# A change to a kernel

A Trainium2 kernel in Tile for eight cores. Each change is traced through the code before it is run; then its result is given, and at the end why.

## The inputs

From the reference program:

~~~python
kernel_name = 'mk_recurrent_d1_jaxref_r8_0c49fc'
~~~

The reference program's inputs, by name, type and shape, before any split over the cores:

~~~text
L0_attn_x: bfloat16 [2, 512, 512]
L0_attn_wq_a: bfloat16 [192, 512]
L0_attn_q_norm_w: bfloat16 [192]
L0_attn_wq_b: bfloat16 [6144, 192]
L0_attn_wkv_a: bfloat16 [128, 512]
L0_attn_kv_norm_w: bfloat16 [64]
L0_attn_wkv_b: bfloat16 [8192, 64]
L0_attn_wo: bfloat16 [512, 4096]
L0_ffn_W_base: bfloat16 [512, 512]
L0_ffn_b_base: bfloat16 [512]
L0_ffn_W_router: bfloat16 [8, 512]
L0_ffn_lora_A: bfloat16 [8, 16, 512]
L0_ffn_lora_B: bfloat16 [8, 512, 16]
~~~

## The kernel

This version passes the check below. Parts that the changes do not touch are left out, as marked.

~~~python
import random
import ml_dtypes
import numpy as np
from concourse import bass, mybir
from concourse.libnrt import (TRN2_NUM_CORES_PER_NODE, PhysicalAddress, get_dma_mask_from_physical,
                              logical_to_physical_core_id)
BF = mybir.dt.bfloat16
F32 = mybir.dt.float32
ALU = mybir.AluOpType
ACTF = mybir.ActivationFunctionType
AX = mybir.AxisListType
NEG = -1.0e30
SCALE = float(192.0 ** -0.5)
def input_shard_spec():
    g = ("core_b", "hbm")
    h = ("core_b", "hbm", "core_a")
    return {
        "L0_attn_x": ("core_a", g, None),
        "L0_attn_wq_b": (h, None),
        "L0_attn_wkv_b": (h, None),
        "L0_attn_wo": (None, h),
    }
def xfer(mask, dpa, sem, src, dst):
    return bass.RemoteDMATransfer(dma_engine_mask=mask, srcs=[src],
                                  dsts=[bass.Dst(dst, rid=dpa.rid, pnc=dpa.pnc, write_sem=sem)])
def consts():
    bf = ml_dtypes.bfloat16
    freqs = (1.0 / 10000.0 ** (np.arange(0, 64, 2, dtype=np.float32) / 64)).astype(np.float32)
    ang = np.outer(np.arange(512, dtype=np.float32), freqs).astype(np.float32)
    cos, sin = np.cos(ang), np.sin(ang)
    cosT = np.tile(np.repeat(cos.T, 2, 0), (2, 1))
    sinT = np.tile(np.stack([-sin.T, sin.T], 1).reshape(64, 512), (2, 1))
    rope_k = np.concatenate([np.repeat(cos, 2, 1), -sin, sin], 1).reshape(512, 128).astype(bf)
    return np.concatenate([cosT, sinT], 1).astype(bf), rope_k
class Plan:
    HOP = {"PE": 0.20, "ACT": 0.16, "DVE": 0.16, "POOL": 0.12, "X": 0.0, "OUT": 0.0}
    GATED = ("PE", "ACT", "DVE")
    def __init__(self, free, slots):
        self.free, self.slots, self.tasks = dict(free), dict(slots), []
    def buf(self, tag):
        return {"tag": tag, "users": [], "tile": None, "held": False}
    def add(self, engines, rank, deps, fn, bufs=(), lag=0.0, hold=0.0, gate=False):
        t = {"eng": list(engines.items()), "rank": rank, "deps": [d for d in deps if d is not None], "fn": fn, "bufs": bufs, "lag": lag, "hold": hold,
             "n": len(self.tasks), "gate": gate, "end": None, "by": None}
        for b in bufs:
            b["users"].append(t)
        self.tasks.append(t)
        return t
    def at(self, time):
        return {"end": time, "by": "X", "lag": 0.0, "n": None}
    def prepare(self):
        tasks = self.tasks
        self.deps = [[d["n"] for d in t["deps"] if d["n"] is not None] for t in tasks]
        self.base = [max([d["end"] for d in t["deps"] if d["n"] is None], default=0.0) for t in tasks]
# ... lines 55 to 58 left out
        bufs = []
# ... lines 60 to 63 left out
        self.bufs = bufs
        index = {id(b): k for k, b in enumerate(bufs)}
        self.tb = [[index[id(b)] for b in t["bufs"]] for t in tasks]
# ... lines 67 to 159 left out
def kernel(tc, ins, outs):
    nc = tc.nc
    NODE = TRN2_NUM_CORES_PER_NODE
    POOL = mybir.EngineType.Pool
# ... lines 164 to 166 left out
    wo, W_base, b_base = ins["L0_attn_wo"], ins["L0_ffn_W_base"], ins["L0_ffn_b_base"]
    W_router, lora_A, lora_B = ins["L0_ffn_W_router"], ins["L0_ffn_lora_A"], ins["L0_ffn_lora_B"]
# ... lines 169 to 172 left out
    with tc.sbuf_pool(name="sb", bufs=1) as sb, tc.sbuf_pool(name="wk", bufs=3) as wk, \
            tc.psum_pool(name="ps", bufs=2) as ps:
        T = lambda shape, dt, name: sb.tile(shape, dt, name=name)
        xs = T([128, 512], BF, "xs")
        wqa = T([96, 2, 512], BF, "wqa")
        wkva = T([128, 512], BF, "wkva")
        wla = T([128, 512], BF, "wla")
        wr = T([8, 512], BF, "wr")
        ropek = T([128, 128], BF, "ropek")
        kvw = T([128, 64], BF, "kvw")
        qnw_b = T([96, 2], BF, "qnw_b")
        mask = T([128, 128], BF, "mask")
        wkvs = T([128, 4, 2, 64], BF, "wkvs")
        wnope = T([128, 4, 192], BF, "wnope")
        wpe = T([128, 2, 192], BF, "wpe")
        rope = T([128, 1024], BF, "rope")
        won = T([128, 4, 512], BF, "won")
        wb = T([128, 4, 512], BF, "wb")
        lb = T([128, 4, 8, 16], BF, "lb")
        bB = T([128, 512], BF, "bB")
        nc.sync.dma_start(out=xs[:], in_=x[:, :])
        nc.sync.dma_start(out=wqa[:], in_=wq_a[:, :].rearrange("(k p) d -> p k d", p=96))
        nc.sync.dma_start(out=wkva[:], in_=wkv_a[:, :])
        pid = nc.sync.partition_id()
        tokblk = nc.sync.snap((pid % 4) * 128)
        nc.sync.dma_start(out=ropek[:], in_=ropek_d[bass.ds(tokblk, 128), :])
        nc.sync.dma_start(out=kvw[:], in_=kv_norm_w[:].partition_broadcast(128))
        nc.sync.dma_start(out=wla[:], in_=lora_A[:, :, :].rearrange("e r d -> (e r) d"))
        nc.sync.dma_start(out=wr[:], in_=W_router[:, :])
        nc.sync.dma_start(out=wkvs[:], in_=wkv_b[:, :].rearrange("(h d) c -> d h c", d=128).rearrange("d (h two) c -> d h two c", two=2))
        wqv = wq_b[:, :].rearrange("(h d) r -> d h r", d=192)
        nc.sync.dma_start(out=wnope[:], in_=wqv[0:128])
        nc.sync.dma_start(out=qnw_b[:], in_=q_norm_w[:].rearrange("(k p) -> p k", p=96))
        wqp = wq_b[:, :].rearrange("(p two d) r -> two d p r", two=2, d=192)
        nc.sync.dma_start(out=wpe[0:64], in_=wqp[0, 128:192])
        nc.sync.dma_start(out=wpe[64:128], in_=wqp[1, 128:192])
        nc.sync.dma_start(out=rope[:], in_=rope_d[:, :])
        def late_loads():
            nc.vector.memset(won[0:1, 0, 0:1], 0.0)
            nc.sync.dma_start(out=won[:], in_=wo[:, :].rearrange("(n p) v -> p n v", p=128))
        def ffn_loads():
            nc.scalar.copy(wb[0:1, 0, 0:1], ones[0:1, 0:1])
            nc.scalar.copy(lb[0:1, :, 0, 0:1], ones[0:1, 0:4].unsqueeze(2))
            nc.scalar.copy(bB[0:1, 0:1], ones[0:1, 0:1])
            nc.sync.dma_start(out=wb[:], in_=W_base[:, :].rearrange("(n p) d -> p n d", p=128))
            for n in range(4):
                nc.sync.dma_start(out=lb[:, n], in_=lora_B[:, n * 128:(n + 1) * 128, :].rearrange("e o r -> o e r"))
            nc.sync.dma_start(out=bB[:], in_=b_base[:].partition_broadcast(128))
        cosT, sinT = rope[:, 0:512], rope[:, 512:1024]
        wkn = lambda h: wkvs[:, h, 0, :]
        wv = lambda h: wkvs[:, h, 1, :]
        ones = T([128, 128], BF, "ones")
        ident = T([128, 128], BF, "ident")
        mhalf = T([128, 2], F32, "mhalf")
        tri = T([128, 128], BF, "tri")
        QTs = T([96, 2, 128], BF, "QTs")
# ... lines 229 to 231 left out
        nc.vector.memset(KCs[:, 192:194], 1.0)
        with tc.manual_schedule(engines={POOL}):
            nc.gpsimd.memset(ones[:], 1.0)
            nc.gpsimd.affine_select(ident[:], ones[:], pattern=[[-1, 128]], base=0, channel_multiplier=1,
                                    compare_op=ALU.is_equal, fill=0.0)
            nc.gpsimd.memset(mhalf[:], -0.5)
            nc.gpsimd.affine_select(tri[:], ones[:], pattern=[[1, 128]], base=0, channel_multiplier=-1,
                                    compare_op=ALU.is_ge, fill=0.0)
        QTa = T([96, 4, 2, 128], BF, "QTa")
        KCa = T([128, 4, 194], BF, "KCa")
        gxr = T([128, 4, 2, 128], BF, "gxr")
        W1b = T([96, 2, 2, 256], BF, "W1b")
        wvob = T([128, 2, 512], BF, "wvob")
        rec = [T([128, 4, 128], BF, f"rec{i}") for i in range(4)]
        fin = [T([128, 2, 512], BF, f"fin{i}") for i in range(4)]
        with tc.manual_schedule(engines={POOL}):
            nc.gpsimd.memset(mask[:], 0.0)
            nc.gpsimd.affine_select(mask[:], mask[:], pattern=[[-1, 128]], base=0, channel_multiplier=1,
                                    compare_op=ALU.is_ge, fill=NEG)
        def F(shape, dt):
            return ps.tile(shape, dt, name="F", tag="F", bufs=1)
        def S():
            return ps.tile([128, 512], F32, name="S", tag="S", bufs=4)
        sems_n = 13
        cc_cm = tc.collective(replica_groups=[list(range(8))],
                              shared_outs=[QTa[:], KCa[:], gxr[:], W1b[:], wvob[:]] + [r[:] for r in rec] + [f[:] for f in fin], sems=sems_n)
        with cc_cm as cc:
            sQ, sK, sG = cc.sems[0:3]
            srec, sfin = cc.sems[3:7], cc.sems[7:11]
            sW, sV = cc.sems[11:13]
            def arms():
                for arm in tc.SwitchCoreId([POOL], n=512):
                    me = arm.logical % 8
                    base = arm.logical - me
                    phys = lambda r: logical_to_physical_core_id((base + r) % NODE, arm.node_id_4, trn_type="TRN2")
                    yield arm, me, phys
            def to_group(sem, src, dst):
                for arm, me, phys in arms():
                    cc.remote_dma_fused([xfer(0xF << (4 * d), PhysicalAddress.from_phys(phys(me - me % 4 + d)), sem.sem,
                                              src(d), dst(me % 4)) for d in range(4)])
            def to_partner(sem, src, dst):
                for arm, me, phys in arms():
                    mate = phys((me + 4) % 8)
                    full = get_dma_mask_from_physical(phys(me), mate)
                    bits = [k for k in range(16) if (full >> k) & 1][:8]
                    assert len(bits) == 8
                    cc.remote_dma_fused([xfer(sum(1 << k for k in bits), PhysicalAddress.from_phys(mate), sem.sem, src, dst)])
            st = T([128, 6], F32, "st")
            mv = T([128, 2], F32, "mv")
            nmean = T([128, 1], F32, "nmean")
            ve = T([128, 1], F32, "ve")
            eps = T([128, 1], F32, "eps")
            rstd = T([128, 1], F32, "rstd")
            xc = T([128, 512], BF, "xc")
            xT = T([128, 4, 128], BF, "xT")
            xcT = T([128, 4, 128], BF, "xcT")
            wc = [T([128, 320], BF, f"wc{k}") for k in range(4)]
            wcl = T([128, 4, 136], BF, "wcl")
            jq = T([128, 192], BF, "jq")
            ss = T([128, 2], F32, "ss")
            kt = T([128, 64], BF, "kt")
            t1 = T([128, 64], F32, "t1")
            t2 = T([128, 32, 2], F32, "t2")
            rr = T([128, 2], F32, "rr")
            qn = T([128, 192], BF, "qn")
# ... lines 297 to 300 left out
            def absorb_k():
                pa = S()
                for k in range(2):
                    for h in range(4):
                        nc.tensor.matmul(pa[0:96, k * 256 + h * 64:k * 256 + h * 64 + 64], lhsT=wnope[:, h, k * 96:(k + 1) * 96],
                                         rhs=wkn(h), start=True, stop=True)
                return pa
            def absorb_pe():
                pb = ps.tile([128, 2, 2, 128], F32, name="PT", tag="PT", bufs=1)
                for k in range(2):
                    for p in range(2):
                        nc.tensor.matmul(pb[0:96, k, p, :], lhsT=wpe[:, p, k * 96:(k + 1) * 96], rhs=ident[:], start=True, stop=True)
                return pb
            def put_k(pa):
                for k in range(2):
                    nc.vector.tensor_scalar(W1[:, k, :, 0:128], pa[0:96, k * 256:k * 256 + 256].rearrange("p (a b) -> p a b", a=2),
                                            qnw[:, k:k + 1], None, op0=ALU.mult)
            def put_pe(k, pb):
                nc.scalar.mul(W1[:, k, :, 128:256], pb[0:96, k], qnw[:, k:k + 1])
            with tc.manual_schedule(engines={mybir.EngineType.PE, mybir.EngineType.Activation, mybir.EngineType.DVE, POOL}):
                pw_ = ps.tile([128, 256], F32, name="O", tag="O", bufs=2)
# ... lines 322 to 326 left out
                nc.vector.tensor_scalar(ve[:], mv[:, 1:2], 1e-5, None, op0=ALU.add)
                nc.gpsimd.tensor_tensor(rstd[:], ve[:], mhalf[:, 0:1], op=ALU.pow)
                nc.vector.tensor_scalar(nmean[:], mv[:, 0:1], -1.0, None, op0=ALU.mult)
                nc.vector.tensor_scalar(eps[:], ve[:], 1e-6, None, op0=ALU.mult)
                def fill(n, cols=256):
                    for _ in range(n):
                        nc.tensor.matmul(pw_[:, 0:cols], lhsT=wrm[:, 0:128], rhs=wrm[:, 0:cols], start=True, stop=True)
                pts = [ps.tile([128, 320], BF, name="S", tag="S", bufs=4) for k in range(4)]
                for group in (rows[0:2], rows[2:3]):
                    for k in range(4):
                        for src, c0, n in group:
                            nc.tensor.transpose(pts[k][:, c0:c0 + n], src[:, k * 128:(k + 1) * 128], ident[0:n, 0:n])
                px = F([128, 4, 128], BF)
                for k in range(4):
                    nc.tensor.transpose(px[:, k, :], xc[:, k * 128:(k + 1) * 128], ident[:])
                for k in range(4):
                    if k % 2:
                        nc.scalar.copy(wc[k][:], pts[k][:])
                    else:
                        nc.vector.tensor_copy(wc[k][:], pts[k][:])
                nc.vector.tensor_copy(xcT[:], px[:])
                fill(2)
                pr, pv = S()[:, 0:192], S()[:, 0:128]
                for k in range(4):
                    nc.tensor.matmul(pr, lhsT=xcT[:, k, :], rhs=wc[k][:, 0:192], start=(k == 0), stop=(k == 3))
                for k in range(4):
                    nc.tensor.matmul(pv, lhsT=xcT[:, k, :], rhs=wc[k][:, 192:320], start=(k == 0), stop=(k == 3))
                ptl = ps.tile([128, 4, 136], BF, name="PT", tag="PT", bufs=1)
                for k in range(4):
                    nc.tensor.transpose(ptl[:, k, 0:128], wla[:, k * 128:(k + 1) * 128], ident[:])
                    nc.tensor.transpose(ptl[:, k, 128:136], wr[:, k * 128:(k + 1) * 128], ident[0:8, 0:8])
                fill(4)
                nc.scalar.activation(jq[:], pr, ACTF.Square, scale=float(192 ** -0.5), accum_out=ss[:, 0:1])
                nc.scalar.activation(jq[:, 0:64], pv[:, 0:64], ACTF.Square, scale=0.125, accum_out=ss[:, 1:2])
                for k in range(2):
                    nc.vector.tensor_scalar(rr[:, k:k + 1], ss[:, k:k + 1], eps[:], None, op0=ALU.add)
                    nc.gpsimd.tensor_tensor(rr[:, k:k + 1], rr[:, k:k + 1], mhalf[:, 0:1], op=ALU.pow)
                pe = pv[:, 64:128].rearrange("p (i two) -> p two i", two=2)
                nc.vector.scalar_tensor_tensor(t1[:], pv[:, 64:128], rstd[:], ropek[:, 0:64], op0=ALU.mult, op1=ALU.mult)
                nc.vector.scalar_tensor_tensor(t2[:, :, 0], pe[:, 1, :], rstd[:], ropek[:, 64:96], op0=ALU.mult, op1=ALU.mult)
                nc.vector.scalar_tensor_tensor(t2[:, :, 1], pe[:, 0, :], rstd[:], ropek[:, 96:128], op0=ALU.mult, op1=ALU.mult)
                nc.vector.tensor_scalar(qn[:], pr, rr[:, 0:1], None, op0=ALU.mult)
                nc.vector.scalar_tensor_tensor(KCs[:, 128:192], pv[:, 0:64], rr[:, 1:2], kvw[:], op0=ALU.mult, op1=ALU.mult)
# ... lines 370 to 401 left out
                PEC = 0.000513
                def ptile(b, shape, dt):
                    b["tile"] = ps.tile(shape, dt, name=b["tag"], tag=b["tag"], bufs={"S": 4, "PT": 1, "O": 2, "F": 1}[b["tag"]])
                    return b["tile"]
                def engine(e):
                    return {"DVE": nc.vector, "POOL": nc.gpsimd}[e]
                def copy(e, out, in_):
                    nc.scalar.copy(out, in_) if e == "ACT" else engine(e).tensor_copy(out, in_)
                xQ, xK = g.at(11.65), g.at(11.65)
                cc.wait_inc(sQ, 8, acquire=[QTa[:]])
                cc.wait_inc(sK, 8, acquire=[KCa[:]])
                t_k = g.add({"DVE": 0.78}, -100, [], lambda e: put_k(pa))
                g.add({"ACT": 0.6}, -97, [], lambda e: ffn_loads())
                t_w = g.add({"POOL": 1.0}, -98, [t_k],
                            lambda e: (to_partner(sW, W1[:].rearrange("p a b c -> p (a b c)"), W1b[:].rearrange("p a b c -> p (a b c)")),
                                       cc.wait_inc(sW, 8, acquire=[W1b[:]])), lag=1.8)
                wvo = T([128, 2, 512], BF, "wvo")
                wots = [T([128, 2, 512], BF, f"wot{p}") for p in range(2)]
                tv = []
                for p in range(2):
                    bt, bw = g.buf("PT"), g.buf("F")
                    def wo_t(e, p=p, bt=bt):
                        pt = ptile(bt, [128, 2, 512], BF)
                        for q in range(2):
                            for n in range(4):
                                h = 2 * p + q
                                nc.tensor.transpose(pt[:, q, n * 128:(n + 1) * 128], won[:, n, h * 128:(h + 1) * 128], ident[:])
                    def wo_m(e, p=p, bw=bw):
                        pw = ptile(bw, [128, 512], F32)
                        for q in range(2):
                            nc.tensor.matmul(pw[q * 64:(q + 1) * 64, :], lhsT=wv(2 * p + q), rhs=wots[p][:, q, :], start=True, stop=True)
                    a = g.add({"PE": 0.53}, 1.15 + p, [g.at(13.2)], wo_t, bufs=[bt])
                    b = g.add({"DVE": 0.6, "ACT": 0.904}, 1.16 + p, [a], lambda e, p=p, bt=bt: copy(e, wots[p][:], bt["tile"][:]), bufs=[bt])
                    c = g.add({"PE": 0.75}, 2.5 + p, [b], wo_m, bufs=[bw])
                    tv.append(g.add({"DVE": 0.6, "ACT": 0.478}, 2.6 + p, [c], lambda e, p=p, bw=bw: copy(e, wvo[:, p, :], bw["tile"][:]), bufs=[bw]))
                t_v = g.add({"POOL": 1.0}, 5, tv + [t_w],
                            lambda e: (to_partner(sV, wvo[:].rearrange("p a b -> p (a b)"), wvob[:].rearrange("p a b -> p (a b)")),
                                       cc.wait_inc(sV, 8, acquire=[wvob[:]])), lag=1.8)
                qT = [T([128, 2, 512], BF, f"qT{p}") for p in range(4)]
                q_ready = {}
                def query(p, rank, src):
                    parts = {}
                    for o in (1, 0):
                        b = g.buf("S")
                        def mm(e, o=o, b=b):
                            dst = ptile(b, [128, 512], F32)
                            for k in range(2):
                                nc.tensor.matmul(dst[:].rearrange("p (a b) -> p a b", a=4),
                                                 lhsT=(W1 if p < 2 else W1b)[:, k, p % 2, o * 128:(o + 1) * 128],
                                                 rhs=QTa[:, :, k, :], start=(k == 0), stop=(k == 1))
                        parts[o] = (g.add({"PE": 1024 * PEC}, rank + 0.01 * (o or 3), src, mm, bufs=[b]), b)
                    yb, ys, ty, tz = (T([128, 512], BF, f"{n}{p}") for n in ("yb", "ys", "ty", "tz"))
                    by = parts[1][1]
                    cy = g.add({"ACT": 0.478, "DVE": 0.6}, rank + 0.1, [parts[1][0]], lambda e: copy(e, yb[:], by["tile"][:]), bufs=[by])
                    sh = g.add({"DVE": 0.335}, rank + 0.1, [cy], lambda e: nc.vector.stream_shuffle(
                        ys[:].bitcast(mybir.dt.int32), yb[:].bitcast(mybir.dt.int32), [k ^ 1 for k in range(32)]))
                    ry = g.add({"DVE": 0.335}, rank + 0.11, [cy], lambda e: nc.vector.tensor_tensor(ty[:], yb[:], cosT, op=ALU.mult))
                    rz = g.add({"DVE": 0.335}, rank + 0.12, [sh], lambda e: nc.vector.tensor_tensor(tz[:], ys[:], sinT, op=ALU.mult))
                    bx = parts[0][1]
                    for q in range(2):
                        lo, hi = q * 64, q * 64 + 64
                        cx = g.add({"ACT": 0.478, "DVE": 0.6}, rank + 0.2 + 0.01 * q, [parts[0][0]],
                                   lambda e, q=q, lo=lo, hi=hi: copy(e, qT[p][0:64, q, :], bx["tile"][lo:hi, :]), bufs=[bx])
                        ad = g.add({"DVE": 0.335}, rank + 0.2 + 0.01 * q, [ry, rz],
                                   lambda e, q=q, lo=lo, hi=hi: engine(e).tensor_tensor(qT[p][64:128, q, :], ty[lo:hi, :], tz[lo:hi, :], op=ALU.add))
                        q_ready[2 * p + q] = [cx, ad]
                part = [T([128, 512], BF, f"part{i}") for i in range(4)]
                sec = T([128, 4, 128], BF, "sec")
                gx = T([128, 4, 2, 128], BF, "gx")
                pv_done, pos = {}, {}
                state = {"rank": 0.0}
                def unit(i, heads):
                    r = state["rank"]
                    state["rank"] += 1.0
                    nb, n = i + 1, len(heads)
                    nk = nb * 128
                    bs, bt = g.buf("S"), g.buf("PT")
                    nm = T([128, n], F32, f"nm{i}_{heads[0]}")
                    P = wk.tile([128, n, nk], BF, name="P", bufs=5)
                    PT = wk.tile([128, n, nb, 128], BF, name="PTs", bufs=4)
                    def f_s(e):
                        s = ptile(bs, [128, 512], F32)
                        for a, h in enumerate(heads):
                            o = a * nk
                            nc.tensor.matmul(s[:, o:o + nk].rearrange("p (a b) -> p a b", a=nb), lhsT=qT[h // 2][:, h % 2, i * 128:(i + 1) * 128],
                                             rhs=KCa[:, 0:nb, 0:128], start=True, stop=False)
                            nc.tensor.matmul(s[:, o + i * 128:o + nk], lhsT=ident[:], rhs=mask[:], start=False, stop=True)
                    def f_max(e):
                        nc.vector.tensor_reduce(nm[:], bs["tile"][:, 0:n * nk].rearrange("p (a b) -> p a b", a=n), axis=AX.X, op=ALU.max, negate=True)
                    def f_exp(e):
                        for a in range(n):
                            nc.scalar.activation(P[:, a, :], bs["tile"][:, a * nk:(a + 1) * nk], ACTF.Exp, bias=nm[:, a:a + 1], scale=1.0)
                    def f_t(e):
                        pt = ptile(bt, [128, n, nb, 128], BF)
                        for a in range(n):
                            for t in range(nb):
                                nc.tensor.transpose(pt[:, a, t, :], P[:, a, t * 128:(t + 1) * 128], ident[:])
                    def f_pv(e):
                        for a, h in enumerate(heads):
                            if pos[i, h // 4]["tile"] is None:
                                ptile(pos[i, h // 4], [128, 4, 65], F32)
                            O = pos[i, h // 4]["tile"]
                            for t in range(nb):
                                nc.tensor.matmul(O[:, h % 4, :], lhsT=PT[:, a, t, :], rhs=KCa[:, t, 128:193], start=(t == 0), stop=(t == i))
                    need = sum((q_ready[h] for h in heads), []) + [xK]
                    a1 = g.add({"PE": n * (nk + 128) * PEC}, r + 0.5, need, f_s, bufs=[bs])
                    a2 = g.add({"DVE": n * nk / 960 + 0.07}, r + 0.4, [a1], f_max, bufs=[bs])
                    a3 = g.add({"ACT": n * (nk * 0.000833 + 0.146)}, r + 0.3, [a2], f_exp, bufs=[bs])
                    a4 = g.add({"PE": n * nk * PEC}, r + 0.2, [a3], f_t, bufs=[bt])
                    a5 = g.add({"DVE": n * nk * 0.00052 + 0.07, "ACT": n * nk * 0.000833 + 0.055}, r + 0.1, [a4],
                               lambda e: copy(e, PT[:], bt["tile"][:]), bufs=[bt])
                    grp = heads[0] // 4
                    if (i, grp) not in pos:
                        pos[i, grp] = g.buf("O")
                    a6 = g.add({"PE": n * nb * 65 * PEC}, r, [a5], f_pv, bufs=[pos[i, grp]])
                    pv_done.setdefault((i, grp), []).append(a6)
                    return r
                def unit_t(i, heads):
# ... lines 520 to 523 left out
                    PT = wk.tile([128, nb, n, 128], BF, name=f"PX{n}", bufs=4)
# ... lines 525 to 529 left out
                        def f_s(e, ts=ts, bs=bs):
                            s = ptile(bs, [128, 512], F32)
                            for a, t in enumerate(ts):
                                for c in range(0, n, 2):
                                    o = (a * n + c) * 128
                                    dst = s[:, o:o + 256].rearrange("p (a b) -> p a b", a=2)
                                    nc.tensor.matmul(dst, lhsT=KCa[:, t, 0:128], rhs=qT[heads[c] // 2][:, :, i * 128:(i + 1) * 128],
                                                     start=True, stop=True)
                        def f_exp(e, ts=ts, bs=bs):
                            m = len(ts) * n * 128
                            nc.scalar.activation(PT[:, ts[0]:ts[-1] + 1].rearrange("p a b c -> p (a b c)"), bs["tile"][:, 0:m], ACTF.Exp)
# ... lines 541 to 543 left out
                    def f_cut(e):
                        if e == "DVE":
                            nc.vector.tensor_tensor(PT[:, i], PT[:, i], tri[:].unsqueeze(1).to_broadcast([128, n, 128]), op=ALU.mult)
                        else:
                            nc.gpsimd.affine_select(PT[:, i], PT[:, i], pattern=[[0, n], [1, 128]], base=0, channel_multiplier=-1,
                                                    compare_op=ALU.is_ge, fill=0.0)
                    done.append(g.add({"DVE": n * 128 * 0.00052 + 0.07, "POOL": n * 128 * 0.00186}, r + 0.2, [done[-1]], f_cut))
                    def f_pv(e):
                        for a, h in enumerate(heads):
                            if pos[i, h // 4]["tile"] is None:
                                ptile(pos[i, h // 4], [128, 4, 65], F32)
                            O = pos[i, h // 4]["tile"]
                            for t in range(nb):
                                nc.tensor.matmul(O[:, h % 4, :], lhsT=PT[:, t, a, :], rhs=KCa[:, t, 128:193], start=(t == 0), stop=(t == i))
# ... lines 558 to 563 left out
                RI = T([128, 4, 2, 4], F32, "RI")
# ... lines 565 to 577 left out
                    def test(e):
                        ri = RI[:, lo:lo + len(blocks)].rearrange("p a b c -> p (a b c)")
                        nc.vector.tensor_scalar(cl[:], ri, 1e-30, 1e30, op0=ALU.max, op1=ALU.min)
                        nc.vector.scalar_tensor_tensor(cl[:], cl[:], 1.0, ri, op0=ALU.mult, op1=ALU.is_equal, accum_out=goodb[:])
                    a = g.add({"DVE": 0.45}, r, sum((normed[i] for i in blocks), []), test)
                    a = g.add({"PE": 0.1}, r, [a], lambda e: nc.tensor.matmul(ptile(b, [128, 512], F32)[0:1, 0:1], lhsT=goodb[:], rhs=ones[:, 0:1],
                                                                          start=True, stop=True), bufs=[b])
                    a = g.add({"DVE": 0.1}, r, [a], lambda e: nc.vector.tensor_copy(flag[:], b["tile"][0:1, 0:1]), bufs=[b])
                    return g.add({"PE": 0.1}, r, [a] + [parted[i] for i in blocks] + [t_v], lambda e: fallback(blocks, flag), bufs=[bf_], hold=0.5, gate=True)
                def fallback(blocks, flag):
                    v = nc.values_load(flag[0:1, 0:1], engines=[mybir.EngineType.PE, mybir.EngineType.Activation, mybir.EngineType.DVE])
                    f = lambda shape, dt: ps.tile(shape, dt, name="F", tag="F", bufs=1)
# ... lines 590 to 617 left out
                def finish_block(i, r):
                    oT = T([128, 4, 128], BF, f"oT{i}")
                    es = []
                    for grp in range(2):
# ... lines 622 to 624 left out
                        def norm(e, bo=bo, ri=ri, on=on):
                            nc.vector.reciprocal(ri, bo["tile"][:, :, 64])
                            nc.vector.tensor_tensor(on[:], bo["tile"][:, :, 0:64], ri.unsqueeze(2).to_broadcast([128, 4, 64]), op=ALU.mult)
                        def tr(e, on=on, bf_=bf_):
                            po = ptile(bf_, [128, 2, 128], BF)
                            for a in range(2):
                                nc.tensor.transpose(po[:, a, :], on[:, 2 * a:2 * a + 2, :].rearrange("p a b -> p (a b)"), ident[:])
                        rr_ = r[grp] - 0.5
                        n1 = g.add({"DVE": 0.55}, rr_, pv_done[i, grp], norm, bufs=[bo])
                        normed.setdefault(i, []).append(n1)
                        n2 = g.add({"PE": 0.132}, rr_, [n1], tr, bufs=[bf_])
                        es.append(g.add({"ACT": 0.264, "DVE": 0.198}, rr_, [n2],
                                        lambda e, grp=grp, bf_=bf_: copy(e, oT[:, 2 * grp:2 * grp + 2, :], bf_["tile"][:]), bufs=[bf_]))
                    bp = g.buf("S")
                    def proj(e):
                        pp = ptile(bp, [128, 512], F32)
                        for a in range(4):
                            nc.tensor.matmul(pp[:], lhsT=oT[:, a, :], rhs=(wvo if a < 2 else wvob)[:, a % 2, :], start=(a == 0), stop=(a == 3))
                    p1 = g.add({"PE": 4 * 512 * PEC}, r[1], es + [t_v], proj, bufs=[bp])
                    p2 = g.add({"ACT": 0.478, "DVE": 0.6}, r[1], [p1], lambda e: copy(e, part[i][:], bp["tile"][:]), bufs=[bp])
                    parted[i] = p2
                    def send(e):
                        to_group(srec[i], lambda d: part[i][:, d * 128:(d + 1) * 128], lambda m: rec[i][:, m, :])
                        cc.wait_inc(srec[i], 16, acquire=[rec[i][:]])
                    return lambda dep: g.add({"POOL": 1.0}, r[1], [p2, dep], send, lag=1.2)
                def ffn(rt, r):
                    wbt = T([128, 4, 512], BF, "wbt")
                    lbt = T([128, 512], BF, "lbt")
                    late = g.at(18.0)
                    ev = []
                    for k in range(5):
                        b = g.buf("PT")
                        def tr(e, k=k, b=b):
                            pt = ptile(b, [128, 512], BF)
                            for n in range(4):
                                src = wb[:, n, k * 128:(k + 1) * 128] if k < 4 else lb[:, n].rearrange("o e r -> o (e r)")
                                nc.tensor.transpose(pt[:, n * 128:(n + 1) * 128], src, ident[:])
                        def evac(e, k=k, b=b):
                            if k < 4:
                                copy(e, wbt[:, k, :], b["tile"][:])
                            else:
                                nc.scalar.mul(lbt[:], b["tile"][:], 2.0)
                        a = g.add({"PE": 512 * PEC}, r + 0.1 * k, [late], tr, bufs=[b])
                        ev.append(g.add({"ACT": 0.478, "DVE": 0.335} if k < 4 else {"ACT": 0.478}, r + 0.1 * k, [a], evac, bufs=[b]))
                    bx, bl = g.buf("PT"), g.buf("PT")
                    lg = T([128, 8], F32, "lg")
                    cs8 = T([128, 8], F32, "cs8")
                    mx = T([128, 8], F32, "mx")
                    ng = T([128, 1], F32, "ng")
                    ex = T([128, 8], F32, "ex")
                    me = T([128, 8], F32, "me")
                    dn = T([128, 1], F32, "dn")
                    rd = T([128, 1], F32, "rd")
                    hw = T([128, 128], BF, "hw")
                    hwT = T([128, 128], BF, "hwT")
                    def xtr(e):
                        px = ptile(bx, [128, 4, 128], BF)
                        for k in range(4):
                            nc.tensor.transpose(px[:, k, :], xs[:, k * 128:(k + 1) * 128], ident[:])
                    def logits(e):
                        pl = ptile(bl, [128, 2, 8], F32)
                        for k in range(4):
                            nc.tensor.matmul(pl[:, 0, :], lhsT=ones[:], rhs=wcl[:, k, 128:136], start=(k == 0), stop=(k == 3))
                        for k in range(4):
                            nc.tensor.matmul(pl[:, 1, :], lhsT=xT[:, k, :], rhs=wcl[:, k, 128:136], start=(k == 0), stop=(k == 3))
                    def top(e):
                        pl = bl["tile"]
                        nc.vector.tensor_copy(cs8[:], pl[:, 0, :])
                        nc.vector.scalar_tensor_tensor(lg[:], cs8[:], nmean[:], pl[:, 1, :], op0=ALU.mult, op1=ALU.add)
                        nc.vector.max(mx[:], lg[:])
                        nc.vector.tensor_scalar(ng[:], mx[:, 0:1], rstd[:], -1.0, op0=ALU.mult, op1=ALU.mult)
                    def gate(e):
                        nc.vector.scalar_tensor_tensor(me[:], lg[:], mx[:, 1:2], ex[:], op0=ALU.is_ge, op1=ALU.mult, accum_out=dn[:])
                        nc.vector.reciprocal(rd[:], dn[:])
                        nc.vector.scalar_tensor_tensor(hw[:].rearrange("p (e r) -> p e r", e=8), lh[:].rearrange("p (e r) -> p e r", e=8), rd[:],
                                                       me[:].unsqueeze(2).to_broadcast([128, 8, 16]), op0=ALU.mult, op1=ALU.mult)
                    a = g.add({"PE": 0.27}, rt, [], xtr, bufs=[bx])
                    a = g.add({"ACT": 0.478, "DVE": 0.335}, rt, [a], lambda e: copy(e, xT[:], bx["tile"][:]), bufs=[bx])
                    a = g.add({"PE": 0.3}, rt, [a], logits, bufs=[bl])
                    a = g.add({"DVE": 0.6}, rt, [a], top, bufs=[bl])
                    a = g.add({"ACT": 0.29}, rt, [a], lambda e: nc.scalar.activation(ex[:], lg[:], ACTF.Exp, bias=ng[:], scale=rstd[:]))
                    a = g.add({"DVE": 0.7}, rt, [a], gate)
                    bh = g.buf("PT")
                    a = g.add({"PE": 0.07}, rt, [a], lambda e: nc.tensor.transpose(ptile(bh, [128, 128], BF)[:], hw[:], ident[:]), bufs=[bh])
                    hwt = g.add({"ACT": 0.16, "DVE": 0.132}, rt, [a], lambda e: copy(e, hwT[:], bh["tile"][:]), bufs=[bh])
                    bg = g.buf("PT")
                    z = T([128, 512], F32, "z")
                    th = T([128, 512], F32, "th")
                    def base(e):
                        pg = ptile(bg, [128, 512], F32)
                        for k in range(4):
                            nc.tensor.matmul(pg[:], lhsT=xcT[:, k, :], rhs=wbt[:, k, :], start=(k == 0), stop=False)
                        nc.tensor.matmul(pg[:], lhsT=hwT[:], rhs=lbt[:], start=False, stop=True)
                    def out_g(e):
                        nc.vector.scalar_tensor_tensor(gx[:, :, 0, :], th[:].rearrange("p (d c) -> p d c", d=4), 1.0,
                                                       z[:].rearrange("p (d c) -> p d c", d=4), op0=ALU.add, op1=ALU.mult)
                    a = g.add({"PE": 5 * 512 * PEC}, r + 1, ev + [hwt], base, bufs=[bg])
                    a = g.add({"DVE": 0.6}, r + 1, [a], lambda e: nc.vector.scalar_tensor_tensor(z[:], bg["tile"][:], rstd[:], bB[:], op0=ALU.mult, op1=ALU.add), bufs=[bg])
                    a = g.add({"ACT": 0.52}, r + 1, [a], lambda e: nc.scalar.activation(th[:], z[:], ACTF.Tanh, scale=0.5))
                    a = g.add({"DVE": 0.6}, r + 1, [a], out_g)
                    c = g.add({"POOL": 0.55}, r, [], lambda e: nc.gpsimd.tensor_copy(gx[:, :, 1, :], xs[:].rearrange("p (d c) -> p d c", d=4)))
                    def send(e):
                        to_group(sG, lambda d: gx[:, d].rearrange("p a b -> p (a b)"), lambda m: gxr[:, m].rearrange("p a b -> p (a b)"))
                        cc.wait_inc(sG, 16, acquire=[gxr[:]])
                    return g.add({"POOL": 1.0}, r + 1, [a, c], send, lag=1.2)
                def to_rank0(blocks, sem, last):
                    for arm, me, phys in arms():
                        full = get_dma_mask_from_physical(phys(me), phys(0))
                        w = 2 if len(blocks) > 1 else 4
                        bits = [k for k in range(16) if (full >> k) & 1][-w * len(blocks):]
                        cc.remote_dma_fused([xfer(sum(1 << k for k in bits[w * n:w * n + w]), PhysicalAddress.from_phys(phys(0)),
                                                  sem.sem, sec[:, i, :], fin[i][:, me // 4, me % 4 * 128:me % 4 * 128 + 128])
                                             for n, i in enumerate(blocks)])
                        if me == 0 and last:
                            for n, done in enumerate(groups):
                                cc.wait_inc(sfin[n], 32 if len(done) == 1 else 16 * len(done), acquire=[fin[i][:] for i in done])
                def combine(i, r, deps):
                    tb = T([128, 128], F32, f"tb{i}")
                    b = g.buf("S")
                    def total(e):
                        t = ptile(b, [128, 512], F32)
                        for m in range(4):
                            nc.tensor.matmul(t[:, 0:128], lhsT=ident[:], rhs=rec[i][:, m, :], start=(m == 0), stop=(m == 3))
                    def f(e):
                        nc.vector.scalar_tensor_tensor(tb[:], b["tile"][:, 0:128], 0.5, gxr[:, i, 0, :], op0=ALU.mult, op1=ALU.mult)
                        nc.vector.tensor_tensor(sec[:, i, :], tb[:], gxr[:, i, 1, :], op=ALU.add)
                    a = g.add({"PE": 512 * PEC}, r, deps, total, bufs=[b])
                    return g.add({"DVE": 0.54}, r, [a], f)
                query(0, 0.0, [t_k, xQ])
                query(1, 1.0, [t_k, xQ])
                rs = []
                for p in range(4):
                    if p in (1, 2):
                        query(1 + p, state["rank"] + 0.9, [t_w])
                    rs.append(unit_t(3, [2 * p, 2 * p + 1]))
                t_g = ffn(1.12, rs[1] + 0.95)
                send3 = finish_block(3, [rs[1] + 1, rs[3] + 1])
# ... lines 762 to 790 left out
~~~

## The check

Each version is built for the chip and then run in the instruction-level simulator with its race detector on. The run must end, and the outputs must be finite and agree with the reference within bounds. A version can fail by a data race, a semaphore race, a deadlock, NaN or inf, wrong values, a read of memory that it has not written, or a refusal by the build. The simulator fills memory that was never written with NaN and refuses most reads of bytes that still belong to an earlier tile. Tile gives a tile its slot at its first write; tiles of one tag take their slots in the order in which the code first writes them, while other ready work may be reordered; a deadlock over slots is found when the kernel is built.

## Change 1, to the kernel above

~~~diff
--- before.py
+++ after.py
@@ -19,6 +19,9 @@
         "L0_attn_wq_b": (h, None),
         "L0_attn_wkv_b": (h, None),
         "L0_attn_wo": (None, h),
+        "L0_ffn_W_base": (g, None),
+        "L0_ffn_b_base": (g,),
+        "L0_ffn_lora_B": (None, g, None),
     }
 def xfer(mask, dpa, sem, src, dst):
     return bass.RemoteDMATransfer(dma_engine_mask=mask, srcs=[src],
@@ -187,9 +190,9 @@
         wpe = T([128, 2, 192], BF, "wpe")
         rope = T([128, 1024], BF, "rope")
         won = T([128, 4, 512], BF, "won")
-        wb = T([128, 4, 512], BF, "wb")
-        lb = T([128, 4, 8, 16], BF, "lb")
-        bB = T([128, 512], BF, "bB")
+        wb = T([128, 512], BF, "wb")
+        lb = T([128, 8, 16], BF, "lb")
+        bB = T([128, 128], BF, "bB")
         nc.sync.dma_start(out=xs[:], in_=x[:, :])
         nc.sync.dma_start(out=wqa[:], in_=wq_a[:, :].rearrange("(k p) d -> p k d", p=96))
         nc.sync.dma_start(out=wkva[:], in_=wkv_a[:, :])
@@ -211,12 +214,11 @@
             nc.vector.memset(won[0:1, 0, 0:1], 0.0)
             nc.sync.dma_start(out=won[:], in_=wo[:, :].rearrange("(n p) v -> p n v", p=128))
         def ffn_loads():
-            nc.scalar.copy(wb[0:1, 0, 0:1], ones[0:1, 0:1])
-            nc.scalar.copy(lb[0:1, :, 0, 0:1], ones[0:1, 0:4].unsqueeze(2))
+            nc.scalar.copy(wb[0:1, 0:1], ones[0:1, 0:1])
+            nc.scalar.copy(lb[0:1, 0, 0:1], ones[0:1, 0:1])
             nc.scalar.copy(bB[0:1, 0:1], ones[0:1, 0:1])
-            nc.sync.dma_start(out=wb[:], in_=W_base[:, :].rearrange("(n p) d -> p n d", p=128))
-            for n in range(4):
-                nc.sync.dma_start(out=lb[:, n], in_=lora_B[:, n * 128:(n + 1) * 128, :].rearrange("e o r -> o e r"))
+            nc.sync.dma_start(out=wb[:], in_=W_base[:, :])
+            nc.sync.dma_start(out=lb[:], in_=lora_B[:, :, :].rearrange("e o r -> o e r"))
             nc.sync.dma_start(out=bB[:], in_=b_base[:].partition_broadcast(128))
         cosT, sinT = rope[:, 0:512], rope[:, 512:1024]
         wkn = lambda h: wkvs[:, h, 0, :]
@@ -239,7 +241,8 @@
                                     compare_op=ALU.is_ge, fill=0.0)
         QTa = T([96, 4, 2, 128], BF, "QTa")
         KCa = T([128, 4, 194], BF, "KCa")
-        gxr = T([128, 4, 2, 128], BF, "gxr")
+        xhr = T([128, 4, 642], BF, "xhr")
+        xres = T([128, 4, 128], BF, "xres")
         W1b = T([96, 2, 2, 256], BF, "W1b")
         wvob = T([128, 2, 512], BF, "wvob")
         rec = [T([128, 4, 128], BF, f"rec{i}") for i in range(4)]
@@ -254,7 +257,7 @@
             return ps.tile([128, 512], F32, name="S", tag="S", bufs=4)
         sems_n = 13
         cc_cm = tc.collective(replica_groups=[list(range(8))],
-                              shared_outs=[QTa[:], KCa[:], gxr[:], W1b[:], wvob[:]] + [r[:] for r in rec] + [f[:] for f in fin], sems=sems_n)
+                              shared_outs=[QTa[:], KCa[:], xhr[:], xres[:], W1b[:], wvob[:]] + [r[:] for r in rec] + [f[:] for f in fin], sems=sems_n)
         with cc_cm as cc:
             sQ, sK, sG = cc.sems[0:3]
             srec, sfin = cc.sems[3:7], cc.sems[7:11]
@@ -284,7 +287,9 @@
             rstd = T([128, 1], F32, "rstd")
             xc = T([128, 512], BF, "xc")
             xT = T([128, 4, 128], BF, "xT")
-            xcT = T([128, 4, 128], BF, "xcT")
+            xh = T([128, 642], BF, "xh")
+            xcT = xh[:, 0:512].rearrange("p (k t) -> p k t", k=4)
+            hwT = xh[:, 512:640]
             wc = [T([128, 320], BF, f"wc{k}") for k in range(4)]
             wcl = T([128, 4, 136], BF, "wcl")
             jq = T([128, 192], BF, "jq")
@@ -344,7 +349,7 @@
                         nc.scalar.copy(wc[k][:], pts[k][:])
                     else:
                         nc.vector.tensor_copy(wc[k][:], pts[k][:])
-                nc.vector.tensor_copy(xcT[:], px[:])
+                nc.vector.tensor_copy(xcT, px[:])
                 fill(2)
                 pr, pv = S()[:, 0:192], S()[:, 0:128]
                 for k in range(4):
@@ -467,7 +472,7 @@
                         q_ready[2 * p + q] = [cx, ad]
                 part = [T([128, 512], BF, f"part{i}") for i in range(4)]
                 sec = T([128, 4, 128], BF, "sec")
-                gx = T([128, 4, 2, 128], BF, "gx")
+                gl = T([128, 4, 128], BF, "gl")
                 pv_done, pos = {}, {}
                 state = {"rank": 0.0}
                 def unit(i, heads):
@@ -648,24 +653,21 @@
                         cc.wait_inc(srec[i], 16, acquire=[rec[i][:]])
                     return lambda dep: g.add({"POOL": 1.0}, r[1], [p2, dep], send, lag=1.2)
                 def ffn(rt, r):
-                    wbt = T([128, 4, 512], BF, "wbt")
-                    lbt = T([128, 512], BF, "lbt")
-                    late = g.at(18.0)
-                    ev = []
-                    for k in range(5):
-                        b = g.buf("PT")
-                        def tr(e, k=k, b=b):
-                            pt = ptile(b, [128, 512], BF)
-                            for n in range(4):
-                                src = wb[:, n, k * 128:(k + 1) * 128] if k < 4 else lb[:, n].rearrange("o e r -> o (e r)")
-                                nc.tensor.transpose(pt[:, n * 128:(n + 1) * 128], src, ident[:])
-                        def evac(e, k=k, b=b):
-                            if k < 4:
-                                copy(e, wbt[:, k, :], b["tile"][:])
-                            else:
-                                nc.scalar.mul(lbt[:], b["tile"][:], 2.0)
-                        a = g.add({"PE": 512 * PEC}, r + 0.1 * k, [late], tr, bufs=[b])
-                        ev.append(g.add({"ACT": 0.478, "DVE": 0.335} if k < 4 else {"ACT": 0.478}, r + 0.1 * k, [a], evac, bufs=[b]))
+                    wbt = T([128, 4, 128], BF, "wbt")
+                    lbt = T([128, 128], BF, "lbt")
+                    bt = g.buf("PT")
+                    def wtr(e):
+                        pt = ptile(bt, [128, 5, 128], BF)
+                        for k in range(5):
+                            nc.tensor.transpose(pt[:, k, :], wb[:, k * 128:(k + 1) * 128] if k < 4 else lb[:].rearrange("o e r -> o (e r)"), ident[:])
+                    def lev(e):
+                        if e == "ACT":
+                            nc.scalar.mul(lbt[:], bt["tile"][:, 4, :], 2.0)
+                        else:
+                            nc.vector.tensor_scalar(lbt[:], bt["tile"][:, 4, :], 2.0, None, op0=ALU.mult)
+                    a = g.add({"PE": 640 * PEC}, r, [g.at(17.0)], wtr, bufs=[bt])
+                    ev = [g.add({"ACT": 0.478, "DVE": 0.335}, r, [a], lambda e: copy(e, wbt[:], bt["tile"][:, 0:4, :]), bufs=[bt]),
+                          g.add({"ACT": 0.16, "DVE": 0.132}, r + 0.01, [a], lev, bufs=[bt])]
                     bx, bl = g.buf("PT"), g.buf("PT")
                     lg = T([128, 8], F32, "lg")
                     cs8 = T([128, 8], F32, "cs8")
@@ -676,7 +678,6 @@
                     dn = T([128, 1], F32, "dn")
                     rd = T([128, 1], F32, "rd")
                     hw = T([128, 128], BF, "hw")
-                    hwT = T([128, 128], BF, "hwT")
                     def xtr(e):
                         px = ptile(bx, [128, 4, 128], BF)
                         for k in range(4):
@@ -706,27 +707,34 @@
                     a = g.add({"DVE": 0.7}, rt, [a], gate)
                     bh = g.buf("PT")
                     a = g.add({"PE": 0.07}, rt, [a], lambda e: nc.tensor.transpose(ptile(bh, [128, 128], BF)[:], hw[:], ident[:]), bufs=[bh])
-                    hwt = g.add({"ACT": 0.16, "DVE": 0.132}, rt, [a], lambda e: copy(e, hwT[:], bh["tile"][:]), bufs=[bh])
+                    hwt = g.add({"ACT": 0.16, "DVE": 0.132}, rt, [a], lambda e: copy(e, hwT, bh["tile"][:]), bufs=[bh])
+                    rs_ = g.add({"POOL": 0.1}, rt - 0.5, [], lambda e: nc.gpsimd.tensor_copy(xh[:, 640:642].bitcast(F32), rstd[:]))
+                    def send(e):
+                        for arm, me, phys in arms():
+                            trs = []
+                            for d in range(4):
+                                dpa = PhysicalAddress.from_phys(phys(me - me % 4 + d))
+                                trs.append(xfer(0x7 << (4 * d), dpa, sG.sem, xh[:], xhr[:, me % 4]))
+                                trs.append(xfer(0x8 << (4 * d), dpa, sG.sem, xs[:, d * 128:(d + 1) * 128], xres[:, me % 4]))
+                            cc.remote_dma_fused(trs)
+                        cc.wait_inc(sG, 16, acquire=[xhr[:], xres[:]])
+                    sent = g.add({"POOL": 1.0}, rt + 0.5, [hwt, rs_], send, lag=2.5)
                     bg = g.buf("PT")
-                    z = T([128, 512], F32, "z")
-                    th = T([128, 512], F32, "th")
+                    z = T([128, 4, 128], F32, "z")
+                    th = T([128, 4, 128], F32, "th")
                     def base(e):
-                        pg = ptile(bg, [128, 512], F32)
-                        for k in range(4):
-                            nc.tensor.matmul(pg[:], lhsT=xcT[:, k, :], rhs=wbt[:, k, :], start=(k == 0), stop=False)
-                        nc.tensor.matmul(pg[:], lhsT=hwT[:], rhs=lbt[:], start=False, stop=True)
-                    def out_g(e):
-                        nc.vector.scalar_tensor_tensor(gx[:, :, 0, :], th[:].rearrange("p (d c) -> p d c", d=4), 1.0,
-                                                       z[:].rearrange("p (d c) -> p d c", d=4), op0=ALU.add, op1=ALU.mult)
-                    a = g.add({"PE": 5 * 512 * PEC}, r + 1, ev + [hwt], base, bufs=[bg])
-                    a = g.add({"DVE": 0.6}, r + 1, [a], lambda e: nc.vector.scalar_tensor_tensor(z[:], bg["tile"][:], rstd[:], bB[:], op0=ALU.mult, op1=ALU.add), bufs=[bg])
+                        pg = ptile(bg, [128, 4, 128], F32)
+                        for i in range(4):
+                            for k in range(5):
+                                nc.tensor.matmul(pg[:, i, :], lhsT=xhr[:, i, k * 128:(k + 1) * 128], rhs=wbt[:, k, :] if k < 4 else lbt[:],
+                                                 start=(k == 0), stop=(k == 4))
+                    def f_z(e):
+                        for i in range(4):
+                            nc.vector.scalar_tensor_tensor(z[:, i, :], bg["tile"][:, i, :], xhr[:, i, 640:642].bitcast(F32), bB[:], op0=ALU.mult, op1=ALU.add)
+                    a = g.add({"PE": 5 * 512 * PEC}, r + 1, ev + [sent], base, bufs=[bg])
+                    a = g.add({"DVE": 0.8}, r + 1, [a], f_z, bufs=[bg])
                     a = g.add({"ACT": 0.52}, r + 1, [a], lambda e: nc.scalar.activation(th[:], z[:], ACTF.Tanh, scale=0.5))
-                    a = g.add({"DVE": 0.6}, r + 1, [a], out_g)
-                    c = g.add({"POOL": 0.55}, r, [], lambda e: nc.gpsimd.tensor_copy(gx[:, :, 1, :], xs[:].rearrange("p (d c) -> p d c", d=4)))
-                    def send(e):
-                        to_group(sG, lambda d: gx[:, d].rearrange("p a b -> p (a b)"), lambda m: gxr[:, m].rearrange("p a b -> p (a b)"))
-                        cc.wait_inc(sG, 16, acquire=[gxr[:]])
-                    return g.add({"POOL": 1.0}, r + 1, [a, c], send, lag=1.2)
+                    return g.add({"DVE": 0.6}, r + 1, [a], lambda e: nc.vector.scalar_tensor_tensor(gl[:], th[:], 1.0, z[:], op0=ALU.add, op1=ALU.mult))
                 def to_rank0(blocks, sem, last):
                     for arm, me, phys in arms():
                         full = get_dma_mask_from_physical(phys(me), phys(0))
@@ -746,8 +754,8 @@
                         for m in range(4):
                             nc.tensor.matmul(t[:, 0:128], lhsT=ident[:], rhs=rec[i][:, m, :], start=(m == 0), stop=(m == 3))
                     def f(e):
-                        nc.vector.scalar_tensor_tensor(tb[:], b["tile"][:, 0:128], 0.5, gxr[:, i, 0, :], op0=ALU.mult, op1=ALU.mult)
-                        nc.vector.tensor_tensor(sec[:, i, :], tb[:], gxr[:, i, 1, :], op=ALU.add)
+                        nc.vector.scalar_tensor_tensor(tb[:], b["tile"][:, 0:128], 0.5, gl[:, i, :], op0=ALU.mult, op1=ALU.mult)
+                        nc.vector.tensor_tensor(sec[:, i, :], tb[:], xres[:, i, :], op=ALU.add)
                     a = g.add({"PE": 512 * PEC}, r, deps, total, bufs=[b])
                     return g.add({"DVE": 0.54}, r, [a], f)
                 query(0, 0.0, [t_k, xQ])
~~~

### Trace

1. Hunks in order.
- Shard spec: W_base, b_base and lora_B are split four ways on the output axis by `g`.
- `wb` becomes [128,512], `lb` [128,8,16], `bB` [128,128].
- `ffn_loads`: three seed copies, then three DMAs.
- `gxr` becomes `xhr` [128,4,642] and `xres` [128,4,128]; `shared_outs` follows.
- `xcT` and `hwT` become views of `xh` [128,642]; the evacuation writes `xcT`.
- `gx` becomes `gl` [128,4,128].
- `ffn` weights: one PT tile [128,5,128], two evacuations.
- The old `hwT` tile goes; `rs_` and a new send on `sG` are added; `base`, `f_z`, Tanh and `gl` work over four token blocks.
- `combine` reads `gl` and `xres`.

2. Does the local weight shard belong to the columns this rank finishes? `to_group(srec[i], lambda d: part[i][:, d * 128:...])` gives group member d the columns d*128 onward, and `to_rank0` writes `fin[i]` at `me % 4 * 128`. So rank me needs output rows me%4. `x` is split over tokens by the same `g`, and `tokblk` uses `(pid % 4) * 128` for that token block, so the `g` index is the rank modulo 4. A 512-row W_base gives 128 rows, matching `wb`; `b_base` gives 128, matching `bB`; lora_B gives [8,128,16], rearranged to [128,8,16], matching `lb`. The split is the right one.

3. Weight loads. Seeds `wb[0:1, 0:1]`, `lb[0:1, 0, 0:1]` and `bB[0:1, 0:1]` are each one element, and the source is one element of `ones`. Each DMA then fills the whole tile, including the seeded byte. Nothing is left as NaN.

4. Views. `xcT` splits columns 0..511 as k=4, t=128; `hwT` covers 512..639; `rs_` writes 640..641 as one F32. All 642 columns have a writer. The byte offset is 640*2 = 1280, a multiple of 4. In `xhr`, block i has its scalar at 1284*i+1280: 1280, 2564, 3848, 5132, all multiples of 4. The row is 2568 elements, so the partition step is also a whole number of F32 values. The scalar [128,1] is legal at its own dtype. Visible uses `xcT[:, k, :]` work on a view as on a tile.

5. Weight transposes. PT is [128,5,128] bf16, 1280 bytes, under one bank. For k=0, `wb[:, 0:128]` transposes to input by output; k=3 takes 384..511; k=4 takes `lb` as o by (e r), giving (e r) by o. Both evacuations depend only on the transpose task, so ACT and DVE may be assigned to the same bank. Can they collide? The Trainium skill's PSUM page does call two simultaneous engine reads of one bank and quadrant an error. The two reads are of one tile, `bt["tile"]`, and Tile serializes any same-bank pair of two engines within a tensor. Both tasks also list `bufs=[bt]`, so the sole PT slot is not handed on until both are counted. That question is answered by the bank tracker.

6. Send counts. The old group send used four-engine masks from four senders and waited for 16: one increment per engine. The eight-engine partner wait of 8, and the rank-0 waits of 16 per two-engine block and 32 per four-engine block, agree with that rule. The new send per destination has `0x7 << (4 * d)` and `0x8 << (4 * d)`: three plus one increments. Four senders, self included, give 16. For d=0 the masks are 0x7 and 0x8; for d=1, 0x70 and 0x80; for d=3, 0x7000 and 0x8000. None overlap. At 16 every share of both payloads has been counted, so `acquire=[xhr[:], xres[:]]` is justified. `sG` has this one use in the visible code, so no other increments can fill the count.

7. Does a mask of three engines divide 128 partitions? It does not evenly: 128 = 3*42+2. The ordinary DMA's divisor rule concerns an engine count that the DGE derives from dimensions; here the mask is given explicitly. The Trainium skill does not say how a masked remote transfer divides its work. No printed line demands an even division, so this remains a residual risk and not a demonstrated refusal. Shapes do agree: [128,642] to `xhr[:, me % 4]`, and [128,128] to `xres[:, me % 4]`.

8. Ordering before the send. `sent` depends on `hwt` and `rs_`. `xcT` was copied before the planned tasks, and `rstd` was written by Pool in the setup. Tile tracks each writer of `xh` against the DMA read. `xs` is only read after its load. Could the earlier Pool wait stop progress? Each arm issues all transfers before its wait. The send needs router work leading to `hwt`; that work needs `xs`, `wcl`, statistics and local weights, not `sG`. Every rank builds the same task graph, so no printed cycle holds a peer's send behind its own receipt.

9. `base`. First trip i=0,k=0: lhsT is rank 0's [input,token] block, rhs is `wbt[:,0,:]`; output is tokens by 128 columns. A middle trip i=2,k=2 takes columns 256..383. Last i=3,k=4 takes 512..639 with `lbt`. `pg` is 4*128*4 = 2048 bytes, one bank. Each start clears the bank's bits; would that damage block 0 when block 1 starts? Block 0 has already made its k=4 matmul and is never accumulated again; the bits are cleared, not the data. TensorE runs matmuls in order. The sums survive.

10. `f_z` reads one PSUM tensor, one SBUF tensor and block i's rstd, so each sender's token scale reaches its own tokens. Tanh receives z*0.5, and `gl` is (th+1)*z. `combine` multiplies by 0.5, preserving SiLU. The doubled LoRA term holds on either `lev` engine. `xres[:, i]` carries rank i's tokens in this rank's columns, as `gxr[:, i, 1]` did.

11. Removed waits. The former `sG` wait ordered `gxr`; now `t_g` follows `f_z`, `base` and `sent`, so it covers both receive tiles and `gl`. The calls passing deps to `combine` and sends are in omitted lines. In the previous design those reads also came after `t_g`'s acquire. `gl` and `xres` are named writers before their reads, and Tile tracks the cross-engine dependencies.

12. Space falls: weights and transposed weights shrink by several KiB, more than the growth of `xhr`, `xres` and `xh`.

13. Weighing: no certain fault follows. The riskiest new access is the receive into `xhr` through three-engine masks; `cc.wait_inc(sG, 16, acquire=[xhr[:], xres[:]])` closes its ordering by (3+1)*4. The uneven division and left-out planner are the remaining doubts. The forecast is a pass.

Verdict before the run: it passes the check (chance of passing: 76 in 100).

### Result

The version produced NaN or inf.

~~~text
concourse.bass_interp.WorkerFailure: Worker process crashed during simulation: 6 (exit code 1), 8 (exit code 1)
Worker 6 raised bass_rust.NonfiniteError: xh_183 has 1 nan elements, 0.0012169003115264797%
(The other workers' errors are in this exception's `raised`, and on stderr.)
~~~

## Trying a fix

`xh_183` is the send tile `xh`: one element in 128 * 642 = 82176 is 0.0012169%. `rs_` writes an F32 `rstd` through a bitcast over bf16 columns 640 and 641, and the new send reads `xh[:]` as bf16. The low half of an fp32 number is mantissa bits; where its bits 7 to 14 are all ones and its lower seven are not all zero, it is a bf16 NaN. About one value in 256 does so, and a core has 128, so workers 6 and 8 failing fits. Step 4 checked alignment, not these halves. The repair has to send finite bf16 elements: a rounded part and a remainder, added in fp32 by the receiver. This also cures the copies in `xhr` and keeps the single payload and its count.

~~~diff
--- before.py
+++ after.py
@@ -709,5 +709,8 @@
                     a = g.add({"PE": 0.07}, rt, [a], lambda e: nc.tensor.transpose(ptile(bh, [128, 128], BF)[:], hw[:], ident[:]), bufs=[bh])
                     hwt = g.add({"ACT": 0.16, "DVE": 0.132}, rt, [a], lambda e: copy(e, hwT, bh["tile"][:]), bufs=[bh])
-                    rs_ = g.add({"POOL": 0.1}, rt - 0.5, [], lambda e: nc.gpsimd.tensor_copy(xh[:, 640:642].bitcast(F32), rstd[:]))
+                    def split(e):
+                        nc.vector.tensor_copy(xh[:, 640:641], rstd[:])
+                        nc.vector.scalar_tensor_tensor(xh[:, 641:642], xh[:, 640:641], -1.0, rstd[:], op0=ALU.mult, op1=ALU.add)
+                    rs_ = g.add({"DVE": 0.14}, rt - 0.5, [], split)
                     def send(e):
                         for arm, me, phys in arms():
@@ -721,4 +724,5 @@
                     sent = g.add({"POOL": 1.0}, rt + 0.5, [hwt, rs_], send, lag=2.5)
                     bg = g.buf("PT")
+                    rsx = T([128, 4], F32, "rsx")
                     z = T([128, 4, 128], F32, "z")
                     th = T([128, 4, 128], F32, "th")
@@ -730,6 +734,7 @@
                                                  start=(k == 0), stop=(k == 4))
                     def f_z(e):
+                        nc.vector.tensor_tensor(rsx[:], xhr[:, :, 640], xhr[:, :, 641], op=ALU.add)
                         for i in range(4):
-                            nc.vector.scalar_tensor_tensor(z[:, i, :], bg["tile"][:, i, :], xhr[:, i, 640:642].bitcast(F32), bB[:], op0=ALU.mult, op1=ALU.add)
+                            nc.vector.scalar_tensor_tensor(z[:, i, :], bg["tile"][:, i, :], rsx[:, i:i + 1], bB[:], op0=ALU.mult, op1=ALU.add)
                     a = g.add({"PE": 5 * 512 * PEC}, r + 1, ev + [sent], base, bufs=[bg])
                     a = g.add({"DVE": 0.8}, r + 1, [a], f_z, bufs=[bg])
~~~

Both halves are now true bf16 numbers, and their fp32 sum keeps about sixteen bits of `rstd`, far finer than the bf16 operands around it. The send masks and the count of 16 are unchanged; `rsx` adds 32 bytes per partition. The split moves to DVE, where mixed F32 and bf16 inputs already occur, so the planned order may shift. A fault in the three-engine masks or in a left-out line could still show behind the first one. A pass is likely. Chance of passing: 80 in 100.

The patched version passed the check.

The pass confirms that the split scalar removes the NaN and stays within the bounds; no chip run was made. The patch changes the payload so that no bf16 element of it is NaN, and gives up fp32's last bits of `rstd` and its copy on Pool. The receiver computes with the same scalar up to those bits, so the patch only quiets the check: the F32 pair would have arrived intact. The try says that the repair has to send finite bf16 elements; sending `rstd` from an F32 tile of its own was not tried, so the run does not show that. The try reads worker 8 as the same fault and `xh[:]` in the send as the read; the message details only worker 6 and names no instruction. The move to DVE was not tested alone.

## Why change 1 failed

The deciding rule is that finiteness is judged under the dtype through which the bytes are seen, not under the one through which they were written. The message does not spell it out; its count of bf16 elements supports it. Before the change these bytes were not sent: each rank's own `rstd` was applied as F32 before the group send.

On a chip only the checker objects: the transfer has one dtype at both ends, and `f_z` reads the pair as one fp32 scalar.

The trace in hindsight. Step 4 went wrong. It says "The scalar [128,1] is legal at its own dtype" and checks offsets and writers, yet assumes that a bitcast at write and read settles the dtype everywhere. The transfer between them, `xfer(0x7 << (4 * d), dpa, sG.sem, xh[:], xhr[:, me % 4])`, carries no bitcast. Step 7 compared shapes at that line and not what the last two columns hold. That bf16 read was visible before the run; that the simulator tests such bytes for NaN was learned only from the result. Step 13 named the receive into `xhr` as the riskiest access, while the tile in the message is `xh`, the send's source.

Step 8 speaks of an "earlier Pool wait"; `cc.wait_inc` by default executes nothing and holds no engine, so issuing before it was not what prevented a hang. The step also gives each arm a wait, while the printed `cc.wait_inc(sG, 16, acquire=[xhr[:], xres[:]])` stands after the loop over the arms.

The three-engine masks that step 7 doubted are unchanged in the patched version, and it passed; no chip run is shown. The total of step 6, (3+1)*4 = 16, recounts correctly.

To carry over. When a change packs fp32 bits into a bf16 tile, check every access that reads those bytes without the bitcast, transfers included: half of a finite fp32 number can be a bf16 NaN. A rounded part and a remainder, each a bf16 number, avoid it at the cost of the last bits.
